# A change to a kernel

A Trainium2 kernel in raw Bass. Each change is traced through the code before it is run; then its result is given, and at the end why.

## The inputs

From the reference program:

~~~python
kernel_name = 'mk_hybrid_d1_jaxref_r8_c690c8'
~~~

The reference program's inputs, by name, type and shape:

~~~text
L0_attn_a_x: float32 [1, 1024, 256]
L0_attn_a_Wqkv: float32 [256, 768]
L0_attn_a_Wo: float32 [256, 256]
L0_attn_b_W_c: float32 [256, 64]
L0_attn_b_W_cp: float32 [256, 192]
L0_attn_b_W_qc: float32 [192, 2048]
L0_attn_b_W_qr: float32 [192, 1024]
L0_attn_b_W_kc: float32 [64, 2048]
L0_attn_b_W_kr: float32 [256, 64]
L0_attn_b_W_v: float32 [64, 2048]
L0_attn_b_W_o: float32 [2048, 256]
L0_attn_b_W_idx: float32 [256, 1024]
L0_attn_b_W_gate: float32 [256, 8]
L0_attn_b_W_sq: float32 [128, 128]
L0_attn_b_W_sk: float32 [128, 128]
L0_attn_b_W_sv: float32 [128, 128]
L0_attn_b_W_iout: float32 [128, 256]
L0_ffn_w_fc: float32 [1024, 256]
L0_ffn_w_proj: float32 [256, 1024]
~~~

## The kernel

This version passes the check below. Parts that the changes do not touch are left out, as marked.

~~~python
from contextlib import ExitStack
import concourse.bass as bass
from concourse import mybir
from concourse.alu_op_type import AluOpType as ALU
import numpy as np
ACT = mybir.ActivationFunctionType
AX = mybir.AxisListType
F32 = mybir.dt.float32
F32R = mybir.dt.float32r
BF16 = mybir.dt.bfloat16
I32 = mybir.dt.int32
P = 128
S = 1024
D = 256
NT = S // P
KO = D // P
NH = 16
# ... lines 18 to 20 left out
BANK = 512
QL, KVL = 192, 64
QL2 = QL - P
# ... lines 24 to 28 left out
class Stage:
    def __init__(self, ctx, nc, name):
        self.ctx, self.nc, self.name, self.made = ctx, nc, name, {}
    def __call__(self, what):
        if what not in self.made:
            self.made[what] = self.ctx.enter_context(self.nc.semaphore(f"{self.name}_{what}"))
# ... lines 35 to 59 left out
def project_a(nc, ctx, k, io):
    s = Stage(ctx, nc, "pa")
    jobs = [(what, g, h) for what in ("k", "q") for h in range(2) for g in range(4)]
# ... lines 63 to 66 left out
    with nc.Block() as block:
        @block.sync
        def _(sp):
            x = io["L0_attn_a_x"].rearrange("a (t p) d -> p (a t) d", p=P)
            sp.dma_start(k.x[:, 0:NT // 2, :], x[:, 0:NT // 2, :]).then_inc(s("x_first"), 16)
            sp.dma_start(k.x[:, NT // 2:NT, :], x[:, NT // 2:NT, :]).then_inc(s("x_second"), 16)
            sp.dma_start(k.w_fc[:, :, :], io["L0_ffn_w_fc"].rearrange("(t p) n -> p t n", p=P)).then_inc(s("w_ffn"), 16)
            sp.dma_start(k.w_pr[:, :, :], io["L0_ffn_w_proj"].rearrange("(t p) n -> p t n", p=P)).then_inc(s("w_ffn"), 16)
            sp.dma_start(k.mask[:, :], io["mask"]).then_inc(s("mask"), 16)
            sp.dma_start(k.sel_f[:, :, :], io["sel"]).then_inc(s("sel"), 16)
            sp.wait_ge(s("wo_zero"), 1)
            for j in range(4):
                src = io["L0_attn_a_Wo"].rearrange("(g j d) n -> j d g n", j=4, d=HD)[j]
                sp.dma_start(k.w_o[32 * j:32 * j + HD, :, :], src).then_inc(s("w_o"), 16)
            sp.wait_ge(s("w_o"), 16 * 4)
# ... lines 82 to 90 left out
        def _(pe):
# ... lines 92 to 103 left out
            pe.wait_ge(s("ident"), 16)
# ... lines 105 to 107 left out
            for n, (what, g, half) in enumerate(jobs):
                w = k.wk2 if what == "k" else k.wq2
                if n == 4:
                    for t in range(4, NT):
                        turn_x(t)
                    pe.wait_ge(s("xT"), NT)
                if n < 4:
                    pe.wait_ge(s("xT"), 4)
                else:
                    pe.wait_ge(s("hi"), n - 3)
                    pe.wait_ge(s("lo"), n - 3)
# ... lines 119 to 137 left out
        def _(act):
            act.dma_start(k.ident[:, :], io["ident"]).then_inc(s("ident"), 16)
            act.dma_start(k.w_qkv[:, :, :], io["L0_attn_a_Wqkv"].rearrange("(a p) n -> p a n", p=P)).then_inc(s("w_qkv"), 16)
            act.dma_start(k.cols[:, :], io["cols"]).then_inc(s("cols"), 16)
# ... lines 142 to 148 left out
            def out_x(t):
                act.wait_ge(s("turned"), t + 1 if t < 4 else (t | 1) + 1)
                act.activation(k.xT[:, :, t * P:(t + 1) * P], turned_x(t).rearrange("p (a n) -> p a n", a=KO),
                               ACT.Copy).then_inc(s("xT"), 1)
            for t in range(4):
                out_x(t)
            for n, (what, g, half) in enumerate(jobs):
# ... lines 156 to 159 left out
                sl = slice(half * BANK, (half + 1) * BANK)
                if what == "k":
                    if n >= 2:
                        act.wait_ge(s("lo"), n - 1)
                    act.activation(k.khi[:, n % 2, :], k.ps[:, n % 4, :], ACT.Copy).then_inc(s("hi"), 1)
                else:
                    act.activation(k.qhi[:, g, sl], k.ps[:, n % 4, :], ACT.Copy, scale=float(HD) ** -0.5).then_inc(s("hi"), 1)
# ... lines 167 to 176 left out
        def _(dve):
            c = Chain(dve, s("dve"))
            def ternarise(n):
                flat = weights[n][:, :, :].rearrange("p a b -> p (a b)")
                c.step(dve.tensor_scalar(k.tmp2k[:, :], flat, k.nthr[:, n:n + 1], None, ALU.is_lt))
                dve.scalar_tensor_tensor(out=flat, in0=flat, scalar=k.thr[:, n:n + 1], in1=k.tmp2k[:, :],
                                         op0=ALU.is_gt, op1=ALU.subtract).then_inc(s("tern"), 1)
                dve.wait_ge(s("tern"), n + 1)
            for half, loaded in enumerate(("x_first", "x_second")):
                ts = slice(half * NT // 2, (half + 1) * NT // 2)
                dve.wait_ge(s(loaded), 16)
# ... lines 188 to 190 left out
                for t in range(ts.start, ts.stop):
                    dve.tensor_scalar(k.xn[:, t, :], k.x[:, t, :], k.mv[:, t, 0:1], k.rstd[:, t:t + 1],
                                      ALU.subtract, ALU.mult).then_inc(s("xn"), 1)
            dve.wait_ge(s("cols"), 16)
            dve.wait_ge(s("w_ffn"), 32)
            for n, (what, g, half) in enumerate(jobs):
# ... lines 197 to 201 left out
                sl = slice(half * BANK, (half + 1) * BANK)
                if what == "k":
                    hi = k.khi[:, n % 2, :].bitcast(F32)
                    c.step(dve.tensor_scalar(k.tmp512[:, :], hi, k.cols[:, 1:2], None, ALU.mult))
                    dve.scalar_tensor_tensor(out=k.khl[:, g, sl], in0=k.ps[:, n % 4, :], scalar=k.cols[:, 0:1],
                                             in1=k.tmp512[:, :], op0=ALU.mult, op1=ALU.add).then_inc(s("lo"), 1)
                    dve.wait_ge(s("lo"), n + 1)
                else:
                    dve.scalar_tensor_tensor(out=k.qlo[:, g, sl], in0=k.ps[:, n % 4, :], scalar=float(HD) ** -0.5,
                                             in1=k.qhi[:, g, sl].bitcast(F32), op0=ALU.mult, op1=ALU.subtract).then_inc(s("lo"), 1)
# ... lines 212 to 220 left out
            dve.wait_ge(s("ident"), 16)
            c.step(dve.tensor_copy(k.ident_bf[:, :], k.ident[:, :]))
            c.step(dve.tensor_copy(k.mask_bf[:, :], k.mask[:, :]))
def attention(nc, ctx, k, name, hu, passes, value, width, lag_short, pool_unit=None, extra=None):
# ... lines 225 to 247 left out
    def probs_of(i, c0, c1):
        at = (first_ch[i] % 6) * BANK
# ... lines 250 to 368 left out
def attend_a(nc, ctx, k):
    def masked(pool, s, u, g, qt):
        for part, q in enumerate((k.qhi, k.qlo)):
            src = q[:, g, qt * P:(qt + 1) * P].bitcast(F32).unsqueeze(1).broadcast_to([P, 4, P])
            row = k.cols[:, 4:8].unsqueeze(2).broadcast_to([P, 4, P])
            pool.tensor_tensor(k.qm[:, u % 2, part, :, :], src, row, ALU.mult).then_inc(s("q_masked"), 1)
# ... lines 375 to 378 left out
def finish_attention(nc, ctx, k, name, ng, sel, row=None):
    s = Stage(ctx, nc, name)
    parts = [(half, g) for half in range(2) for g in range(ng)]
    def of(n):
        half, g = parts[n]
# ... lines 384 to 386 left out
    def lo(eng, n, sem):
        g, sl = of(n)
        eng.wait_ge(s("o_hi"), n + 1)
        eng.tensor_tensor(k.o_lo[:, g, sl], k.oT[:, g, sl], k.o_hi[:, g, sl].bitcast(F32), ALU.subtract).then_inc(s(sem), 1)
    with nc.Block() as block:
        @block.tensor
        def _(pe):
            def spread_product(n):
                g, sl = of(n)
                if n >= 4:
                    pe.wait_ge(s("o_norm"), n - 3)
                pe.matmul(k.ps[:, n % 4, :], sel[:, g, :], k.rT[:, sl], start=True, stop=True).then_inc(s("spread"), 1)
# ... lines 399 to 410 left out
            if row is not None:
                pe.matmul(k.ps[:, 7, 0:D], k.ones[0:1, :], row, start=True, stop=True).then_inc(s("row"), 1)
            pe.wait_ge(s("parts"), 1)
# ... lines 414 to 427 left out
        def _(act):
            act.activation(k.wo_hi[:, :, :], k.w_out[:, :, :], ACT.Copy).then_inc(s("w_hi"), 1)
            if row is not None:
                act.wait_ge(s("row"), 1)
                act.activation(k.row_all[:, :], k.ps[:, 7, 0:D], ACT.Copy).then_inc(s("row_out"), 1)
            act.wait_ge(s("rT"), 1)
            act.activation(k.rT[:, :], k.ps[0:96, 6, :].bitcast(BF16), ACT.Copy).then_inc(s("rT_out"), 1)
            for n in range(len(parts)):
                g, sl = of(n)
                act.wait_ge(s("o_norm"), n + 1)
                act.activation(k.o_hi[:, g, sl], k.oT[:, g, sl], ACT.Copy).then_inc(s("o_hi"), 1)
# ... lines 439 to 447 left out
        def _(dve):
            c = Chain(dve, s("dve"))
            def normalise(n):
                g, sl = of(n)
# ... lines 452 to 458 left out
            def add(t):
                dve.wait_ge(s("proj"), t + 1)
                dve.tensor_tensor(k.x[:, t, :], k.ps[:, 4 + t % 2, 0:D], k.x[:, t, :], ALU.add).then_inc(s("x_new"), 1)
# ... lines 462 to 465 left out
            for part in range(3):
                r = k.r3[:, :, 32 * part:32 * part + NH]
                if part == 2:
                    dve.tensor_copy(r, k.den[:, :, :]).then_inc(s("parts"), 1)
# ... lines 470 to 473 left out
            dve.tensor_tensor(k.wo_lo[:, :, :], k.w_out[:, :, :], k.wo_hi[:, :, :].bitcast(F32), ALU.subtract).then_inc(s("w_lo"), 1)
# ... lines 475 to 487 left out
def ffn(nc, ctx, k, name, out=None, beside=None):
# ... lines 489 to 497 left out
    with nc.Block() as block:
        @block.tensor
        def _(pe):
            def turn(n, src, w):
                if n >= 3:
                    pe.wait_ge(s("hi"), n - 2)
                    pe.wait_ge(s("lo"), n - 2)
# ... lines 505 to 507 left out
            def fc(t):
                pe.wait_ge(s("hi"), x_turn(t) + 1)
                pe.wait_ge(s("lo"), x_turn(t) + 1)
                if t >= 2:
                    pe.wait_ge(s("gelu"), t - 1)
                for n in range(2):
                    for m, (part, a) in enumerate([(part, a) for part in range(2) for a in range(KO)]):
                        ins = pe.matmul(k.ps[:, 2 * (t % 2) + n, :], k.xqT[:, t % 3, part, a, :],
                                        k.t_fc[:, a, n * BANK:(n + 1) * BANK], start=(m == 0), stop=(m == 2 * KO - 1))
                ins.then_inc(s("fc"), 1)
            def proj(t):
                pe.wait_ge(s("hi"), hidden_turn(t) + 2)
                pe.wait_ge(s("lo"), hidden_turn(t) + 2)
                if t >= 1:
                    pe.wait_ge(s("o_raw"), t)
                for f in range(FO):
                    for part in range(2):
                        ins = pe.matmul(k.ps[:, 7, 0:D], k.hT[:, t % 2, part, f, :], k.t_pr[:, f, :],
                                        start=(f == 0 and part == 0), stop=(f == FO - 1 and part == 1))
                ins.then_inc(s("proj"), 1)
            for t in range(NT + 3):
                if 1 <= t < NT + 1:
                    fc(t - 1)
                if t < NT:
# ... lines 532 to 535 left out
                    turn(x_turn(t), k.xn[:, t, :], KO)
                if 2 <= t < NT + 2:
                    pe.wait_ge(s("h_clip"), t - 1)
                    for c in range(2):
                        turn(hidden_turn(t - 2) + c, k.hc[:, (t - 2) % 2, c * BANK:(c + 1) * BANK], 4)
# ... lines 541 to 543 left out
        def _(act):
# ... lines 545 to 548 left out
            for t in range(NT + 4):
                if t >= 4:
                    act.wait_ge(s("proj"), t - 3)
                    act.activation(k.o_raw[:, t - 4, :], k.ps[:, 7, 0:D], ACT.Copy).then_inc(s("o_raw"), 1)
                if t < NT:
                    if t >= 3:
                        act.wait_ge(s("fc"), t - 2)
                    hi(x_turn(t), k.xqT[:, t % 3], KO, 0)
# ... lines 557 to 583 left out
        def _(pool):
            for t in range(2, NT + 1):
                if t < NT:
                    pool.tensor_scalar(k.xn[:, t, :], k.x[:, t, :], k.mv[:, t, 0:1], None, ALU.subtract).then_inc(s("x_centred"), 1)
# ... lines 588 to 594 left out
        def _(dve):
            c = Chain(dve, s("dve"))
            def x_all(t):
                xc = k.xn[:, t, :]
                c.step(dve.tensor_scalar(xc, k.x[:, t, :], k.mv[:, t, 0:1], None, ALU.subtract))
# ... lines 600 to 613 left out
            def lo(n, buf, w, b0):
                dve.wait_ge(s("hi"), n + 1)
                dve.tensor_tensor(dst(buf, 1, w, b0), k.ps[:, 4 + n % 3, 0:w * P], dst(buf, 0, w, b0).bitcast(F32),
                                  ALU.subtract).then_inc(s("lo"), 1)
            x_all(0)
            x_all(1)
            for t in range(NT + 2):
                if t < NT:
                    lo(x_turn(t), k.xqT[:, t % 3], KO, 0)
# ... lines 623 to 629 left out
                if t >= 2:
                    for n, buf, b0 in chunks(t - 2):
                        lo(n, buf, 4, b0)
# ... lines 633 to 641 left out
        if beside is not None:
            @block.sync
            def _(sp):
                beside.sync(sp)
        if out is not None:
            @block.sync
            def _(sp):
                for t in range(NT):
                    sp.wait_ge(s("x_new"), t + 1)
                    sp.dma_start(out[0, t * P:(t + 1) * P, :], k.x[:, t, :]).then_inc(s("stored"), 16)
                sp.wait_ge(s("stored"), 16 * NT)
class LoadB:
    def __init__(self, ctx, nc, k, io):
        self.s, self.k, self.io = Stage(ctx, nc, "lb"), k, io
# ... lines 656 to 679 stand in the diff
def prepare_b(nc, ctx, k, io):
    s = Stage(ctx, nc, "pb")
    J = IH * TOPK
    order = ([("w", h) for h in range(8)] + [("a", 0), ("a", 1)] + [("x", t) for t in range(NT)]
             + [("sparse", 1), ("k", 0), ("k", 1), ("cp", 0), ("sparse", 2), ("cp", 1), ("sparse", 3), ("cp", 2)]
             + [("sparse", 4), ("cp", 3), ("sparse", 5), ("vo", 0), ("sparse", 6)]
             + [("vo", n) for n in range(1, 4)] + [("sparse", 7), ("w", 8), ("w", 9), ("sparse", 8), ("w", 10)]
             + [("w", 11), ("sparse", 9), ("w", 12), ("w", 13), ("w", 14), ("w", 15), ("sparse", 10), ("c", 0), ("a", 2)]
# ... lines 688 to 693 stand in the diff
        @block.sync
        def _(sp):
            for dst, src in ((k.w_gate[:, :, :], io["L0_attn_b_W_gate"].rearrange("(a p) n -> p a n", p=P)),
                             (k.small[:, :], io["small"])):
                sp.dma_start(dst, src).then_inc(s("gate_loaded"), 16)
            for dst, src in ((k.w_idx[:, :, :], io["L0_attn_b_W_idx"].rearrange("(a p) n -> p a n", p=P)),
                             (k.w_s[:, 0, :], io["L0_attn_b_W_sq"]), (k.w_s[:, 1, :], io["L0_attn_b_W_sk"]),
                             (k.w_s[:, 2, :], io["L0_attn_b_W_sv"]), (k.w_s[:, 3, :], io["L0_attn_b_W_iout"][:, 0:DV])):
                sp.dma_start(dst, src).then_inc(s("sparse_loaded"), 16)
            sp.wait_ge(s("job_out"), at[("k", 1)] + 1)
            sp.dma_start(k.kswp[KVL:KVL + 32, :], k.kraw[KVL + 32:P, :]).then_inc(s("swapped"), 16)
            sp.dma_start(k.kswp[KVL + 32:P, :], k.kraw[KVL:KVL + 32, :]).then_inc(s("swapped"), 16)
            sp.wait_ge(s("swapped"), 32)
        @block.tensor
        def _(pe):
            def done(name):
                pe.wait_ge(s("job_out"), at[name] + 1)
            def sparse(n):
                if n == 1:
                    done(("x", NT - 1))
                    pe.wait_ge(s("gate_loaded"), 16 * 2)
                    for half in range(2):
                        for a in range(KO):
                            ins = pe.matmul(k.ps[0:IH, 6 + half, :], k.w_gate[:, a, :], k.xT[:, a, half * BANK:(half + 1) * BANK],
                                            start=(a == 0), stop=(a == KO - 1))
# ... lines 719 to 721 left out
                elif n == 3:
                    pe.wait_ge(s("v_onehot"), NT)
                    for a in range(KO):
# ... lines 725 to 727 left out
                elif n == 4:
                    pe.wait_ge(s("sparse_loaded"), 16 * 5)
                    pe.wait_ge(s("v_xsel"), 1)
                    for h in range(IH):
                        for a in range(KO):
                            ins = pe.matmul(ps6[:, h * TOPK:(h + 1) * TOPK], k.w_idx[:, a, h * P:(h + 1) * P],
                                            k.xsel[:, a, h * TOPK:(h + 1) * TOPK], start=(a == 0), stop=(a == KO - 1))
# ... lines 735 to 751 left out
                else:
                    pe.wait_ge(s("v_io"), 1)
                    for h in range(NH):
                        ins = pe.matmul(ps6[0:1, 0:D], k.chain[:, 16 + h // 2:17 + h // 2], k.w_ob[:, h, :],
                                        start=(h == 0), stop=(h == NH - 1))
                ins.then_inc(s("sparse"), 1)
            def job(n, what, i):
# ... lines 759 to 764 stand in the diff
                        ins = pe.transpose(b[:, a * P:(a + 1) * P], k.xn[:, i, a * P:(a + 1) * P], k.ident[:, :])
                elif what == "w":
# ... lines 767 to 793 stand in the diff
                    for t in range(NT):
                        ins = pe.transpose(b[:, t * KVL:(t + 1) * KVL], k.kraw[0:KVL, t * P:(t + 1) * P], k.ident[0:KVL, 0:KVL])
                ins.then_inc(s("job"), 1)
            for what, i in order:
                if what == "sparse":
                    sparse(i)
                else:
                    job(at[(what, i)], what, i)
        @block.scalar
        def _(act):
            for n, (what, i) in enumerate(jobs):
                b = k.ps[:, n % 6, :]
                half = slice((i % 2) * BANK, (i % 2 + 1) * BANK)
# ... lines 807 to 820 stand in the diff
                    parts = [(k.c_tok[:, :, :].rearrange("p t n -> p (t n)"), b)]
                if (what, i) == ("vo", 1):
                    act.wait_ge(s("v_smax"), 1)
                    act.activation(k.sprob[:, :], k.sprob[:, :], ACT.Exp, bias=k.scol[0:J, 0:1], accum_out=k.scol[0:J, 1:2])\
                        .then_inc(s("exp"), 1)
                if (what, i) == ("w", 8):
                    act.wait_ge(s("key"), 2)
                    act.activation(k.k_hi[:, :], k.key[:, :], ACT.Copy).then_inc(s("khi"), 1)
                act.wait_ge(s("job"), n + 1)
                for o, a in parts:
                    ins = act.activation(o, a, ACT.Copy)
                ins.then_inc(s("job_out"), 1)
        @block.vector
        def _(dve):
# ... lines 835 to 846 stand in the diff
            c.step(dve.max_index(k.top_at[:, :], k.top[:, :], k.gT[:, :]))
            c.step(dve.tensor_copy(k.top[:, :], k.top_at[:, :]))
            dve.tensor_tensor(k.bd[:, :, :], k.top[:, :].unsqueeze(1).broadcast_to([IH, IH, TOPK]),
                              eye8.unsqueeze(2).broadcast_to([IH, IH, TOPK]), ALU.mult).then_inc(s("v_index"), 1)
# ... lines 851 to 853 left out
            dve.wait_ge(s("job_out"), at[("k", 1)] + 1)
            dve.tensor_tensor(k.key[:, :], k.kraw[:, :], k.cos[:, :], ALU.mult).then_inc(s("key"), 1)
            sparse_done(3)
            dve.tensor_copy(k.xsel[:, :, :].rearrange("p a b -> p (a b)"), ps7[:, 0:KO * J]).then_inc(s("v_xsel"), 1)
            dve.wait_ge(s("swapped"), 32)
            c.step(dve.tensor_tensor(k.kswp[KVL:P, :], k.kswp[KVL:P, :], k.sin[KVL:P, :], ALU.mult))
            sparse_done(4)
            dve.tensor_copy(k.sel[:, :], ps6[:, 0:J]).then_inc(s("v_sel"), 1)
            dve.wait_ge(s("key"), 1)
            dve.tensor_tensor(k.key[KVL:P, :], k.key[KVL:P, :], k.kswp[KVL:P, :], ALU.add).then_inc(s("key"), 1)
# ... lines 864 to 869 stand in the diff
            dve.tensor_reduce(k.scol[0:J, 0:1], k.sprob[:, :], AX.X, ALU.max, negate=True).then_inc(s("v_smax"), 1)
            dve.wait_ge(s("exp"), 1)
            c.step(dve.reciprocal(k.scol[0:J, 2:3], k.scol[0:J, 1:2]))
            dve.tensor_scalar(k.sprob[:, :], k.sprob[:, :], k.scol[0:J, 2:3], None, ALU.mult).then_inc(s("v_prob"), 1)
# ... lines 874 to 876 left out
            dve.tensor_copy(k.chain[:, 8:8 + IH], ps6[:, 0:IH]).then_inc(s("v_m"), 1)
            sparse_done(9)
            dve.tensor_copy(k.chain[:, 16:16 + IH], ps7[:, 0:IH]).then_inc(s("v_io"), 1)
            dve.wait_ge(s("khi"), 1)
# ... lines 881 to 886 stand in the diff
    SPLIT_AT = (12, 15)
    PER = 2 * NT
    FIRST = ((0, 0), (1, 0), (0, 1), (1, 1))
    def __init__(self, k):
        self.k = k
    def bind(self, s, steps, units):
        self.s, self.pairs = s, NH // 2
    def work(self, i):
        p, at = divmod(i, self.PER)
        if p + 1 >= self.pairs:
            return [], []
        return ([4 * (p + 1) + m for m, x in enumerate(self.HALF_AT if p else self.HALF_AT_0) if x == at],
                [2 * (p + 1) + m for m, x in enumerate(self.SPLIT_AT) if x == at])
    def bank(self, m):
        return self.k.ps[:, m if m < 4 else 7, :]
    def part(self, m):
        return self.FIRST[m] if m < 4 else divmod(m, 2)
    def product(self, pe, m):
        k, s, (h, half) = self.k, self.s, self.part(m)
        if m >= 5:
# ... lines 907 to 914 stand in the diff
        dve.wait_ge(s("q_prod"), m + 1)
        if h >= 2:
            dve.wait_ge(s("q_hi"), h - 1)
            dve.wait_ge(s("q_lo"), h - 1)
        dve.wait_ge(s("q_raw"), m + 1)
        dve.tensor_tensor(k.q1[:, h % 2, sl], self.bank(m), k.cos[:, sl], ALU.mult).then_inc(s("q_cos"), 1)
    def raw(self, act, m):
        k, s, (h, half) = self.k, self.s, self.part(m)
        act.wait_ge(s("q_prod"), m + 1)
        if h >= 2:
            act.wait_ge(s("q_swap0" if h % 2 == 0 else "q_swap1"), 32 * (h // 2))
        act.activation(k.qraw[KVL:P, h % 2, half * BANK:(half + 1) * BANK], self.bank(m)[KVL:P, :], ACT.Copy).then_inc(s("q_raw"), 1)
    def rope_first(self, dve, m):
        k, s, (h, half) = self.k, self.s, self.FIRST[m]
        sl = slice(half * BANK, (half + 1) * BANK)
# ... lines 930 to 933 left out
        w = k.swp[KVL:P, h, sl]
        dve.tensor_tensor(w, w, k.sin[KVL:P, sl], ALU.mult).then_inc(s("q_sin_dve"), 1)
        dve.wait_ge(s("q_sin_dve"), m + 1)
        dve.wait_ge(s("q_cos"), m + 1)
        q = k.q1[KVL:P, h, sl]
        dve.tensor_tensor(q, q, w, ALU.add).then_inc(s("q_rope_first" if half == 0 else "q_rope_dve"), 1)
    def hi_first(self, act, m):
        k, s, (h, half) = self.k, self.s, self.FIRST[m]
        sl = slice(half * BANK, (half + 1) * BANK)
        act.wait_ge(s("q_rope_first" if half == 0 else "q_rope_dve"), h + 1)
        act.wait_ge(s("q_cos"), m + 1)
        act.activation(k.q_hl[:, 0, h, 0, sl], k.q1[:, h, sl], ACT.Copy).then_inc(s("q_hi_first" if half == 0 else "q_hi"), 1)
    def lo_first(self, dve, m):
        k, s, (h, half) = self.k, self.s, self.FIRST[m]
        sl = slice(half * BANK, (half + 1) * BANK)
        dve.wait_ge(s("q_hi_first" if half == 0 else "q_hi"), h + 1)
        dve.wait_ge(s("q_rope_first" if half == 0 else "q_rope_dve"), h + 1)
        dve.tensor_tensor(k.q_hl[:, 0, h, 1, sl], k.q1[:, h, sl], k.q_hl[:, 0, h, 0, sl].bitcast(F32), ALU.subtract)\
            .then_inc(s("q_lo_first" if half == 0 else "q_lo"), 1)
    def rope(self, pool, h):
        k, s = self.k, self.s
        pool.wait_ge(s("q_swap0" if h % 2 == 0 else "q_swap1"), 32 * (h // 2 + 1))
        w = k.swp[KVL:P, h % 2, :]
        pool.tensor_tensor(w, w, k.sin[KVL:P, :], ALU.mult).then_inc(s("q_sin"), 1)
        pool.wait_ge(s("q_sin"), h - 1)
        pool.wait_ge(s("q_cos"), 2 * h + 2)
        q = k.q1[KVL:P, h % 2, :]
# ... lines 961 to 973 left out
    def lo(self, dve, h):
        k, s = self.k, self.s
        dve.wait_ge(s("q_hi"), h + 1)
        self.roped(dve, h)
        if h >= 4:
            dve.wait_ge(s("scores"), self.PER * (h // 2 - 1))
        dve.tensor_tensor(k.q_hl[:, (h // 2) % 2, h % 2, 1, :], k.q1[:, h % 2, :],
                          k.q_hl[:, (h // 2) % 2, h % 2, 0, :].bitcast(F32), ALU.subtract).then_inc(s("q_lo"), 1)
# ... lines 982 to 996 left out
    def pe(self, pe, i):
        for m in self.work(i)[0]:
            self.product(pe, m)
        p, at = divmod(i, self.PER)
# ... lines 1001 to 1006 left out
        if p > 0 and at < 2:
            pe.wait_ge(self.s("q_hi"), 2 * p + at + 1)
            pe.wait_ge(self.s("q_lo"), 2 * p + at + 1)
    def dve(self, dve, i):
# ... lines 1011 to 1016 left out
        for h in self.work(i)[1]:
            self.lo(dve, h)
# ... lines 1019 to 1025 left out
    def pool(self, pool):
        for h in range(2, NH):
            self.rope(pool, h)
    def sync(self, sp):
        k, s = self.k, self.s
        for m, (h, half) in enumerate(self.FIRST):
            sl = slice(half * BANK, (half + 1) * BANK)
            sp.wait_ge(s("q_raw"), m + 1)
            sem = s(f"q_swap_first{h}" if half == 0 else f"q_swap{h}")
            sp.dma_start(k.swp[KVL:KVL + 32, h, sl], k.qraw[KVL + 32:P, h, sl]).then_inc(sem, 16)
            sp.dma_start(k.swp[KVL + 32:P, h, sl], k.qraw[KVL:KVL + 32, h, sl]).then_inc(sem, 16)
        for h in range(2, NH):
            sp.wait_ge(s("q_raw"), 2 * h + 2)
            self.roped(sp, h - 2)
            sem = s("q_swap0" if h % 2 == 0 else "q_swap1")
            sp.dma_start(k.swp[KVL:KVL + 32, h % 2, :], k.qraw[KVL + 32:P, h % 2, :]).then_inc(sem, 16)
            sp.dma_start(k.swp[KVL + 32:P, h % 2, :], k.qraw[KVL:KVL + 32, h % 2, :]).then_inc(sem, 16)
def attend_b(nc, ctx, k):
    def passes(i, u, j, qt):
        q = [k.q_hl[:, (u // NT) % 2, j, part, qt * P:(qt + 1) * P] for part in range(2)]
        return [(q[0], k.k_hi), (q[0], k.k_lo), (q[1], k.k_hi)]
    attention(nc, ctx, k, "ab", 2, passes, lambda b, h: k.c_tok[:, b, :], KVL, 2, extra=QueriesB(k))
def build(nc, io, out):
    with ExitStack() as ctx:
        k = Tensors()
        def sb(name, shape, dt=F32, c=ctx):
            t = c.enter_context(nc.sbuf_tensor(name, shape, dt))
            return t
        k.ps = ctx.enter_context(nc.psum_tensor("banks", [P, 8, BANK], F32))
        k.x = sb("x", [P, NT, D])
        k.xn = sb("xn", [P, NT, D])
        k.t_fc = sb("t_fc", [P, KO, FF], F32R)
        k.t_pr = sb("t_pr", [P, FO, D], F32R)
        k.ident = sb("ident", [P, P])
        k.ident_bf = sb("ident_bf", [P, P], BF16)
        k.mask_bf = sb("mask_bf", [P, P], BF16)
        k.cols = sb("cols", [P, 8])
# ... lines 1063 to 1068 left out
        k.nmax = sb("nmax", [P, NT, NH])
        k.den = sb("den", [P, NT, NH])
        k.r3 = sb("r3", [P, NT, 96], BF16)
        k.rT = sb("rT", [96, S], BF16)
        k.sel_bf = sb("sel_bf", [96, 12, P], BF16)
        with ExitStack() as a:
            k.w_o = sb("w_o_a", [P, 4, D], F32, a)
            k.v_a = sb("v_a", [P, NT, NH, 32], F32, a)
            k.qhi = sb("qhi", [P, 4, S], F32R, a)
            k.qlo = sb("qlo", [P, 4, S], F32R, a)
            k.khl = sb("khl", [P, 4, S], F32R, a)
            with ExitStack() as w:
                k.mask = sb("mask", [P, P], F32, w)
                k.sel_f = sb("sel_f", [96, 12, P], F32, w)
                k.w_qkv = sb("w_qkv", [P, KO, 3 * D], F32, w)
                k.wq2 = sb("wq2", [P, KO, NH, 2, HD], F32, w)
                k.wk2 = sb("wk2", [P, KO, NH, 2, HD], F32, w)
                k.w_fc = sb("w_fc", [P, FO, D], F32, w)
                k.w_pr = sb("w_pr", [P, KO, FF], F32, w)
                k.tmp2k = sb("tmp2k", [P, 2 * S], F32, w)
                k.tern_in = lambda n, b: (k.w_fc[:, 4 * (n % 2) + b, (n // 2) * P:(n // 2 + 1) * P] if n < 4 else
                                          k.w_pr[:, b % 2, (2 * (n - 4) + b // 2) * P:(2 * (n - 4) + b // 2 + 1) * P])
                k.tern_out = lambda n: (k.t_fc[:, n // 2, BANK * (n % 2):BANK * (n % 2 + 1)] if n < 4 else
                                        k.t_pr[:, 2 * (n - 4):2 * (n - 4) + 2, :].rearrange("p a b -> p (a b)"))
                k.xT = sb("xT_a", [P, KO, S], F32, w)
                k.khi = sb("khi", [P, 2, BANK], F32R, w)
                k.tmp512 = sb("tmp512", [P, BANK], F32, w)
                project_a(nc, ctx, k, io)
            k.oT = sb("oT_a", [P, 4, S], F32, a)
            with ExitStack() as w:
                k.qm = sb("qm", [P, 2, 2, 4, P], F32R, w)
                k.prob = sb("prob_a", [P, 3, S], F32, w)
                k.pT = sb("pT_a", [P, 2, 4, S], F32, w)
                attend_a(nc, ctx, k)
            k.w_out = k.w_o
            k.o_hi, k.o_lo = sb("o_hi_a", [P, 4, S], F32R, a), sb("o_lo_a", [P, 4, S], F32R, a)
# ... lines 1105 to 1114 stand in the diff
            with ExitStack() as w:
# ... lines 1116 to 1122 stand in the diff
                    k.w_qr = sb("w_qr", [P, 2, NH * DR], F32, f)
                    alloc_ffn(k, lambda n, sh, dt=F32: sb(n + "_1", sh, dt, f))
# ... lines 1125 to 1131 stand in the diff
                k.small = sb("small", [P, 24 + J], F32, w)
                k.gT, k.top, k.top_at = sb("gT", [IH, S], F32, w), sb("top", [IH, 8], F32, w), sb("top_at", [IH, 8], mybir.dt.uint32, w)
                k.bd, k.onehot, k.xsel = sb("bd", [IH, IH, TOPK], F32, w), sb("onehot", [P, NT, J], F32, w), sb("xsel", [P, KO, J], F32, w)
                k.sel, k.sqk, k.sv = sb("sel", [P, J], F32, w), sb("sqk", [P, 2 * J], F32, w), sb("sv", [J, P], F32, w)
                k.sprob, k.scol, k.chain = sb("sprob", [J, J], F32, w), sb("scol", [P, 4], F32, w), sb("chain", [P, 24], F32, w)
                prepare_b(nc, ctx, k, io)
            k.qraw = k.xn[:, :, :].rearrange("p a b -> p (a b)").rearrange("p (a b) -> p a b", a=2)
            k.oT = sb("oT_b", [P, NH // 2, S], F32, b)
            with ExitStack() as w:
                k.swp = sb("swp", [P, 2, S], F32, w)
                k.q1 = sb("q1", [P, 2, S], F32, w)
                k.q_hl = sb("q_hl", [P, 2, 2, 2, S], F32R, w)
                k.prob = sb("prob_b", [P, 3, S], F32, w)
                k.pT = sb("pT_b", [P, 2, 2, S], F32, w)
                attend_b(nc, ctx, k)
# ... lines 1147 to 1153 stand in the diff
            ffn(nc, ctx, k, "f2", out)
def alloc_ffn(k, sb):
    k.xqT = sb("xqT", [P, 3, 2, KO, P], F32R)
    k.h = sb("h", [P, 2, FF])
    k.hc = sb("hc", [P, 2, FF])
    k.hT = sb("hT", [P, 2, 2, FO, P], F32R)
    k.o_raw = sb("o_raw", [P, NT, D])
    k.nmean, k.hsum, k.hsq = (sb(n, [P, NT]) for n in ("nmean", "hsum", "hsq"))
    k.xbig, k.warm = sb("xbig", [P, NT, 2]), sb("warm", [P, 1])
def constants():
    c = {"ident": np.eye(P, dtype=np.float32)}
    q, kk = np.arange(P)[:, None], np.arange(P)[None, :]
    c["mask"] = np.where(kk > q, np.float32(-1e30), np.float32(0)).astype(np.float32)
    cols = np.zeros((P, 8), np.float32)
    odd = (np.arange(P) // HD) % 2
    cols[:, 0], cols[:, 1] = odd, 1 - 2 * odd
    for j in range(4):
        cols[32 * j:32 * j + 32, 4 + j] = 1
    c["cols"] = cols
    sel = np.zeros((96, 12, P), np.float32)
    for part in range(3):
        for h in range(NH):
            sel[32 * part + h, h // 4, 32 * (h % 4):32 * (h % 4) + 32] = 1
            sel[32 * part + h, 4 + h // 2, KVL * (h % 2):KVL * (h % 2 + 1)] = 1
    c["sel"] = sel
    inv = 1.0 / 10000.0 ** (np.arange(0, DR, 2)[:DR // 2].astype(np.float32) / DR)
    freqs = np.outer(np.arange(S, dtype=np.float32), inv)
    root = (DK + DR) ** -0.25
    cos, sin = np.cos(freqs).T, np.sin(freqs).T
    c["cos"] = (np.concatenate([np.ones((KVL, S)), cos, cos]) * root).astype(np.float32)
    c["sin"] = (np.concatenate([np.zeros((KVL, S)), -sin, sin]) * root).astype(np.float32)
# ... lines 1185 to 1188 left out
    small[:, 16:24] = np.arange(S).reshape(NT, P).T
# ... lines 1190 to 1193 left out
_INS = ["L0_attn_a_x", "L0_attn_a_Wqkv", "L0_attn_a_Wo", "L0_attn_b_W_c", "L0_attn_b_W_cp", "L0_attn_b_W_qc",
        "L0_attn_b_W_qr", "L0_attn_b_W_kc", "L0_attn_b_W_kr", "L0_attn_b_W_v", "L0_attn_b_W_o", "L0_attn_b_W_idx",
        "L0_attn_b_W_gate", "L0_attn_b_W_sq", "L0_attn_b_W_sk", "L0_attn_b_W_sv", "L0_attn_b_W_iout",
        "L0_ffn_w_fc", "L0_ffn_w_proj"]
def kernel(**inputs):
# ... lines 1199 to 1203 left out
    arrays, io = {}, {}
    for name, a in [(n, _np.ascontiguousarray(inputs[n])) for n in _INS] + list(constants().items()):
        arrays[f"in_{name}"] = a
        io[name] = nc.dram_tensor(f"in_{name}", a.shape, _mybir.dt.from_np(a.dtype), kind="ExternalInput").ap()
    out = nc.dram_tensor("out", (1, S, D), F32, kind="ExternalOutput").ap()
    build(nc, io, out)
    r = _run(nc, [arrays], core_ids=[0])
    return r.results[0]["out"]
~~~

## The check

Each version is built for the chip and then run in the instruction-level simulator with its race detector on. The run must end, and the outputs must be finite and agree with the reference within bounds. A version can fail by a data race, a semaphore race, a deadlock, NaN or inf, wrong values, a read of memory that it has not written, or a refusal by the build. The simulator fills memory that was never written with NaN and refuses most reads of bytes that still belong to an earlier tile.

## Change 1, to the kernel above

~~~diff
--- before.py
+++ after.py
@@ -656,24 +656,29 @@
     def sync(self, sp):
         k, io = self.k, self.io
         for dst, src in ((k.w_qr[:, 0, :], io["L0_attn_b_W_qr"][0:P]), (k.w_qr[0:QL2, 1, :], io["L0_attn_b_W_qr"][P:QL]),
+                         (k.w_qr[QL2:P, 1, :], io["L0_attn_b_W_qr"][P:QL]),
                          (k.w_kr[:, :, :], io["L0_attn_b_W_kr"].rearrange("(a p) n -> p a n", p=P))):
             sp.dma_start(dst, src).then_inc(self.s("rope_loaded"), 16)
         for dst, src in ((k.w_qc[:, 0, :], io["L0_attn_b_W_qc"][0:P]), (k.w_qc[0:QL2, 1, :], io["L0_attn_b_W_qc"][P:QL]),
                          (k.w_kc[:, :], io["L0_attn_b_W_kc"]), (k.w_v[:, :], io["L0_attn_b_W_v"]),
                          (k.w_ob[:, :, :], io["L0_attn_b_W_o"].rearrange("(h p) n -> p h n", p=P)),
-                         (k.w_cp[:, :, :], io["L0_attn_b_W_cp"].rearrange("(a p) n -> p a n", p=P)),
+                         (k.w_cp[:, :, 0:QL], io["L0_attn_b_W_cp"].rearrange("(a p) n -> p a n", p=P)),
+                         (k.w_cp[:, :, QL:QL + QL2], io["L0_attn_b_W_cp"].rearrange("(a p) n -> p a n", p=P)[:, :, P:QL]),
                          (k.w_ck[:, :, 0:KVL], io["L0_attn_b_W_c"].rearrange("(a p) n -> p a n", p=P)),
                          (k.cos[:, :], io["cos"]), (k.sin[:, :], io["sin"])):
             sp.dma_start(dst, src).then_inc(self.s("loaded"), 16)
-        sp.wait_ge(self.s("loaded"), 16 * 9)
+        sp.wait_ge(self.s("loaded"), 16 * 10)
     def gpsimd(self, pool):
         k, s = self.k, self.s
-        pool.wait_ge(s("rope_loaded"), 16 * 3)
+        pool.wait_ge(s("rope_loaded"), 16 * 4)
         for half in range(2):
-            for a, rows in ((0, P), (1, QL2)):
-                pool.tensor_copy(k.aw[0:rows, a, :, KVL + 32 * half:KVL + 32 * half + 32],
-                                 k.w_qr[0:rows, a, :].rearrange("p (h f two) -> p h f two", two=2, f=32)[:, :, :, half])\
-                    .then_inc(s("rope_cols"), 1)
+            cols = slice(KVL + 32 * half, KVL + 32 * half + 32)
+            w = [k.w_qr[:, a, :].rearrange("p (h f two) -> p h f two", two=2, f=32)[:, :, :, half] for a in range(2)]
+            pool.tensor_copy(k.aw0[:, :, cols], w[0]).then_inc(s("rope_cols"), 1)
+            pool.tensor_copy(k.aw1[:, :, cols], w[1]).then_inc(s("rope_hi"), 1)
+            pool.wait_ge(s("rope_hi"), half + 1)
+            pool.tensor_tensor(k.aw1[QL2:P, :, cols], w[1][QL2:P], k.aw1[QL2:P, :, cols].bitcast(F32), ALU.subtract)\
+                .then_inc(s("rope_lo"), 1)
             pool.tensor_copy(k.w_ck[:, :, KVL + 32 * half:KVL + 32 * half + 32],
                              k.w_kr[:, :, :].rearrange("p a (f two) -> p a f two", two=2)[:, :, :, half])\
                 .then_inc(s("rope_cols"), 1)
@@ -688,6 +693,9 @@
              + [("a", 3)] + [("vo", n) for n in range(4, 8)])
     jobs = [x for x in order if x[0] != "sparse"]
     at = {j: n for n, j in enumerate(jobs)}
+    lo_jobs = [x for x in jobs if x[0] == "a" or x in (("cp", 2), ("cp", 3))]
+    KC = QL + QL2
+    WV = KC + KVL
     eye8, mean8, tokens, block_mask = k.small[0:IH, 0:IH], k.small[0:J, 8:16], k.small[:, 16:24], k.small[0:J, 24:24 + J]
     ps6, ps7 = k.ps[:, 6, :], k.ps[:, 7, :]
     with nc.Block() as block:
@@ -759,6 +767,8 @@
                 b = k.ps[:, n % 6, :]
                 if n >= 6:
                     done(jobs[n - 6])
+                    if jobs[n - 6] in lo_jobs:
+                        pe.wait_ge(s("lo"), lo_jobs.index(jobs[n - 6]) + 1)
                 if what == "x":
                     pe.wait_ge(s("xn"), i + 1)
                     for a in range(KO):
@@ -767,27 +777,28 @@
                     cols = slice(i * P, (i + 1) * P)
                     pe.transpose(b[:, 0:P], k.w_qc[:, 0, cols], k.ident[:, :])
                     pe.transpose(b[:, P:QL], k.w_qc[0:QL2, 1, cols], k.ident[0:QL2, 0:QL2])
-                    pe.transpose(b[:, QL:QL + KVL], k.w_kc[:, cols], k.ident[0:KVL, 0:KVL])
-                    ins = pe.transpose(b[:, QL + KVL:QL + 2 * KVL], k.w_v[:, cols], k.ident[0:KVL, 0:KVL])
+                    pe.transpose(b[:, QL:KC], k.w_qc[0:QL2, 1, cols], k.ident[0:QL2, 0:QL2])
+                    pe.transpose(b[:, KC:WV], k.w_kc[:, cols], k.ident[0:KVL, 0:KVL])
+                    ins = pe.transpose(b[:, WV:WV + KVL], k.w_v[:, cols], k.ident[0:KVL, 0:KVL])
                 elif what == "k":
                     done(("x", NT - 1))
                     for a in range(KO):
                         ins = pe.matmul(b, k.w_ck[:, a, :], k.xT[:, a, i * BANK:(i + 1) * BANK], start=(a == 0), stop=(a == KO - 1))
                 elif what == "cp":
                     for a in range(KO):
-                        w = k.w_cp[:, a, 0:P] if i < 2 else k.w_cp[:, a, P:QL]
-                        ins = pe.matmul(b if i < 2 else b[0:QL2, :], w, k.xT[:, a, (i % 2) * BANK:(i % 2 + 1) * BANK],
+                        w = k.w_cp[:, a, 0:P] if i < 2 else k.w_cp[:, a, P:QL + QL2]
+                        ins = pe.matmul(b, w, k.xT[:, a, (i % 2) * BANK:(i % 2 + 1) * BANK],
                                         start=(a == 0), stop=(a == KO - 1))
                 elif what == "a":
                     done(("w", 4 * i + 3))
                     for h in range(4):
-                        for part, rows in ((0, P), (1, QL2)):
+                        for part in range(2):
                             w = k.wT[:, (4 * i + h) % 8, :]
-                            ins = pe.matmul(b[0:rows, part * D + h * KVL:part * D + (h + 1) * KVL],
-                                            w[:, part * P:part * P + rows], w[:, QL:QL + KVL], start=True, stop=True)
+                            ins = pe.matmul(b[:, part * D + h * KVL:part * D + (h + 1) * KVL],
+                                            w[:, part * P:(part + 1) * P], w[:, KC:WV], start=True, stop=True)
                 elif what == "vo":
                     for j in range(2):
-                        ins = pe.matmul(b[KVL * j:KVL * (j + 1), 0:D], k.wT[:, (2 * i + j) % 8, QL + KVL:QL + 2 * KVL],
+                        ins = pe.matmul(b[KVL * j:KVL * (j + 1), 0:D], k.wT[:, (2 * i + j) % 8, WV:WV + KVL],
                                         k.w_ob[:, 2 * i + j, :], start=True, stop=True)
                 else:
                     done(("k", 1))
@@ -807,14 +818,14 @@
                 if what == "x":
                     parts = [(k.xT[:, :, i * P:(i + 1) * P], b[:, 0:D].rearrange("p (a n) -> p a n", a=KO))]
                 elif what == "w":
-                    parts = [(k.wT[:, i % 8, :], b[:, 0:QL + 2 * KVL])]
+                    parts = [(k.wT[:, i % 8, :], b[:, 0:WV + KVL])]
                 elif what == "k":
                     parts = [(k.kraw[:, half], b)]
                 elif what == "cp":
-                    parts = [(k.cpT[:, 0, half], b)] if i < 2 else [(k.cpT[0:QL2, 1, half], b[0:QL2, :])]
+                    parts = [(k.cp0[:, half] if i < 2 else k.cp1[:, half], b)]
                 elif what == "a":
-                    parts = [(k.aw[:, 0, 4 * i:4 * i + 4, 0:KVL], b[:, 0:D].rearrange("p (h n) -> p h n", h=4)),
-                             (k.aw[0:QL2, 1, 4 * i:4 * i + 4, 0:KVL], b[0:QL2, D:2 * D].rearrange("p (h n) -> p h n", h=4))]
+                    parts = [(w[:, 4 * i:4 * i + 4, 0:KVL], b[:, part * D:(part + 1) * D].rearrange("p (h n) -> p h n", h=4))
+                             for part, w in enumerate((k.aw0, k.aw1))]
                 elif what == "vo":
                     parts = [(k.w_vo[:, i, :], b[:, 0:D])]
                 else:
@@ -835,12 +846,25 @@
             c = Chain(dve, s("dve"))
             def sparse_done(n):
                 dve.wait_ge(s("sparse"), n)
+            def lo(name):
+                what, i = name
+                b = k.ps[:, at[name] % 6, :]
+                dve.wait_ge(s("job_out"), at[name] + 1)
+                if what == "cp":
+                    half = slice((i - 2) * BANK, (i - 1) * BANK)
+                    ins = dve.tensor_tensor(k.cp1_lo[0:QL2, half], b[0:QL2, :], k.cp1[0:QL2, half].bitcast(F32), ALU.subtract)
+                else:
+                    w = k.aw1[QL2:P, 4 * i:4 * i + 4, 0:KVL]
+                    ins = dve.tensor_tensor(w, b[QL2:P, D:2 * D].rearrange("p (h n) -> p h n", h=4), w.bitcast(F32), ALU.subtract)
+                ins.then_inc(s("lo"), 1)
             layer_stats(dve, c, k, k.x, range(NT))
             c.step(dve.tensor_scalar(k.var[:, :], k.mv[:, :, 1], 1e-5, None, ALU.add))
             rsqrt(dve, c, k.rstd[:, :], k.tmp8[:, :], k.var[:, :])
             for t in range(NT):
                 dve.tensor_scalar(k.xn[:, t, :], k.x[:, t, :], k.mv[:, t, 0:1], k.rstd[:, t:t + 1],
                                   ALU.subtract, ALU.mult).then_inc(s("xn"), 1)
+            lo(("a", 0))
+            lo(("a", 1))
             sparse_done(1)
             c.step(dve.tensor_copy(k.gT[:, :], k.ps[0:IH, 6:8, :].rearrange("p a b -> p (a b)")))
             c.step(dve.max(k.top[:, :], k.gT[:, :]))
@@ -864,6 +888,8 @@
             sparse_done(5)
             dve.tensor_copy(k.sqk[:, :], ps7[:, 0:2 * J]).then_inc(s("v_qkv"), 1)
             dve.tensor_copy(k.sv[:, :], ps7[0:J, 2 * J:2 * J + P]).then_inc(s("v_qkv"), 1)
+            lo(("cp", 2))
+            lo(("cp", 3))
             sparse_done(6)
             c.step(dve.scalar_tensor_tensor(out=k.sprob[:, :], in0=ps6[0:J, 0:J], scalar=float(P) ** -0.5, in1=block_mask,
                                             op0=ALU.mult, op1=ALU.add))
@@ -881,6 +907,8 @@
             c.step(dve.tensor_tensor(k.k_lo[:, :], k.key[:, :], k.k_hi[:, :].bitcast(F32), ALU.subtract))
             sparse_done(10)
             c.step(dve.tensor_copy(k.row[:, :], ps6[0:1, 0:D]))
+            lo(("a", 2))
+            lo(("a", 3))
 class QueriesB:
     HALF_AT = (0, 3, 6, 9)
     HALF_AT_0 = (3, 5, 7, 9)
@@ -907,8 +935,9 @@
             pe.wait_ge(s("q_raw"), m)
             pe.wait_ge(s("q_cos"), m)
         sl = slice(half * BANK, (half + 1) * BANK)
-        pe.matmul(self.bank(m), k.aw[:, 0, h, :], k.cpT[:, 0, sl], start=True, stop=False)
-        pe.matmul(self.bank(m), k.aw[0:QL2, 1, h, :], k.cpT[0:QL2, 1, sl], start=False, stop=True).then_inc(s("q_prod"), 1)
+        pe.matmul(self.bank(m), k.aw0[:, h, :], k.cp0[:, sl], start=True, stop=False)
+        pe.matmul(self.bank(m), k.aw1[:, h, :], k.cp1[:, sl], start=False, stop=False)
+        pe.matmul(self.bank(m), k.aw1[0:QL2, h, :], k.cp1_lo[0:QL2, sl], start=False, stop=True).then_inc(s("q_prod"), 1)
     def cosine(self, dve, m):
         k, s, (h, half) = self.k, self.s, self.part(m)
         sl = slice(half * BANK, (half + 1) * BANK)
@@ -1105,10 +1134,11 @@
             k.wo_hi, k.wo_lo = sb("wo_hi_a", [P, 4, D], F32R, a), sb("wo_lo_a", [P, 4, D], F32R, a)
             finish_attention(nc, ctx, k, "fa", 4, k.sel_bf[:, 0:4, :])
         with ExitStack() as b:
-            k.aw = sb("aw", [P, 2, NH, P], F32, b)
+            k.aw0, k.aw1 = sb("aw0", [P, NH, P], F32, b), sb("aw1", [P, NH, P], F32R, b)
             k.w_vo = sb("w_vo", [P, NH // 2, D], F32, b)
-            k.cpT = sb("cpT", [P, 2, S], F32, b)
-            k.k_hi, k.k_lo = sb("k_hi", [P, S], F32R, b), sb("k_lo", [P, S], F32R, b)
+            k.cp0, k.cp1, k.cp1_lo = sb("cp0", [P, S], F32, b), sb("cp1", [P, S], F32R, b), sb("cp1_lo", [P, S], F32R, b)
+            k.k_hl = sb("k_hl", [P, 2, S], F32R, b)
+            k.k_hi, k.k_lo = k.k_hl[:, 0, :], k.k_hl[:, 1, :]
             k.c_tok = sb("c_tok", [P, NT, KVL], F32, b)
             k.cos, k.sin = sb("cos", [P, S], F32, b), sb("sin", [P, S], F32, b)
             k.row = sb("row", [1, D], F32, b)
@@ -1116,7 +1146,7 @@
                 k.w_ob = sb("w_ob", [P, NH, D], F32, w)
                 k.w_qc = sb("w_qc", [P, 2, NH * DK], F32, w)
                 k.w_kc, k.w_v = sb("w_kc", [KVL, NH * DK], F32, w), sb("w_v", [KVL, NH * DV], F32, w)
-                k.w_cp = sb("w_cp", [P, KO, QL], F32, w)
+                k.w_cp = sb("w_cp", [P, KO, QL + QL2], F32, w)
                 k.w_ck = sb("w_ck", [P, KO, P], F32, w)
                 k.w_kr = sb("w_kr", [P, KO, DR], F32, w)
                 with ExitStack() as f:
@@ -1125,7 +1155,7 @@
                     ffn(nc, ctx, k, "f1", beside=LoadB(ctx, nc, k, io))
                 J = IH * TOPK
                 k.xT = sb("xT_b", [P, KO, S], F32, w)
-                k.wT = sb("wT", [P, 8, QL + 2 * KVL], F32, w)
+                k.wT = sb("wT", [P, 8, QL + QL2 + 2 * KVL], F32, w)
                 k.kraw, k.key, k.kswp = (sb(n, [P, S], F32, w) for n in ("kraw", "key", "kswp"))
                 k.w_gate, k.w_idx, k.w_s = (sb("w_gate", [P, KO, IH], F32, w), sb("w_idx", [P, KO, IH * P], F32, w),
                                             sb("w_s", [P, 4, P], F32, w))
@@ -1147,7 +1177,8 @@
             k.w_out = k.w_vo
             k.o_hi, k.o_lo = sb("o_hi_b", [P, 8, S], F32R, b), sb("o_lo_b", [P, 8, S], F32R, b)
             k.row_all = sb("row_all", [P, D], F32, b)
-            k.wo_hi, k.wo_lo = sb("wo_hi_b", [P, 8, D], F32R, b), sb("wo_lo_b", [P, 8, D], F32R, b)
+            k.wo_hi = sb("wo_hi_b", [P, 8, D], F32R, b)
+            k.wo_lo = k.k_hl[:, :, :].rearrange("p a b -> p (a b)").rearrange("p (a b) -> p a b", a=8)
             finish_attention(nc, ctx, k, "fb", NH // 2, k.sel_bf[:, 4:12, :], row=k.row[:, :])
         with ExitStack() as f:
             alloc_ffn(k, lambda n, sh, dt=F32: sb(n + "_2", sh, dt, f))
~~~

### Trace

1. Hunks in order.
- LoadB.sync: new DMA into `w_qr[64:128,1]`; `w_cp` loaded in two DMAs, columns 0:192 and 192:256; `loaded` wait 144 to 160.
- LoadB.gpsimd: `rope_loaded` wait 48 to 64; rope columns go to `aw0`, `aw1`; new `rope_hi`, `rope_lo`; in-place subtract on `aw1[64:128]`.
- prepare_b: `lo_jobs`, KC=256, WV=320.
- PE job: extra wait on `lo`.
- PE w, cp, a, vo: five transposes, new columns, 128 output rows.
- ACT parts: `wT` 384 wide, `cp0`, `cp1`, `aw0`, `aw1`.
- DVE: `lo()` defined, six calls in three hunks; reads banks, writes `cp1_lo`, `aw1`.
- QueriesB.product: three matmuls.
- build: new tensors, `k_hl`, wider `w_cp` and `wT`, `wo_lo` as a view of `k_hl`.

2. DMA counts. The rope group has 4 DMAs: 64 matches `16 * 4`. The second group has w_qc twice, w_kc, w_v, w_ob, w_cp twice, w_ck, cos, sin: 10, matching `16 * 10`. Each wait is the full total. Shapes: `w_qr[64:128,1]` takes 64 source rows 128:192; `w_cp[:,:,192:256]` takes source columns 128:192. The two `w_cp` destinations are disjoint. No printed line waits on `rope_loaded` except Pool.

3. Pool. Does the subtract read `aw1` before the copy lands? `pool.wait_ge(s("rope_hi"), half + 1)` stands between: value 1 for half 0, 2 for half 1, incremented only by that copy. Half 1 works on columns 96:128, half 0 on 64:96, so no overlap. The following `w_ck` copy touches other tensors. Both subtract inputs start at partition 64. `rope_cols` now totals 4 instead of 6; no printed line waits on it, and a hidden wait for 6 cannot be confirmed from the listing. The printed LoadB functions end without such a wait, and prepare_b is a later block. `w_qr[:,1]` is now written on all 128 partitions, so `w[1]` reads nothing unwritten.

4. Job numbers. w0..7 are 0..7, a0=8, a1=9, x0..7 are 10..17, k0=18, k1=19, cp0..3 are 20..23, vo0..3 are 24..27, w8..15 are 28..35, c0=36, a2=37, a3=38, vo4..7 are 39..42. `lo_jobs` = a0, a1, cp2, cp3, a2, a3, at banks 2, 3, 4, 5, 1, 2. The DVE calls come in that same order, and only DVE increments `lo`, so value i+1 means entry i is done.

5. Bank reuse. Job 14 reuses bank 2 and waits `lo`>=1; job 15 waits 2; job 28 (bank 4) waits 3; job 29 waits 4. Jobs 43 and 44 do not exist, so banks 1 and 2 are next written in attend_b, a later block. Could ACT and DVE meet on a bank? `dve.wait_ge(s("job_out"), at[name] + 1)` comes after ACT's last copy of that job; for an "a" job that last copy is the one into `aw1` from columns 256:512, exactly what `lo` reads. The `aw0` copy before it reads the same bank, other columns, and sits earlier on ACT's strict FIFO queue (the Trainium skill, PSUM page, on engine queues); both are reads.

6. Deadlock test, first pair. DVE issues eight `xn` increments, then waits `job_out`>=9. Jobs 0..9 need only earlier `job_out` values, not DVE. So lo a0, a1 complete and jobs 14, 15 proceed; `sparse_done(1)` follows x7.
Second pair: after `sparse_done(5)`, DVE waits `job_out`>=23 and 24. PE issued cp2 before sparse 4 and cp3 before sparse 5. ACT's extra waits sit at ("vo",1), job 25, and ("w",8), job 28, both later than 23. Then `v_smax` follows sparse 6, which PE issues after vo0. Job 28 waits `lo`>=3, given before `v_smax`. No cycle.
Last pair: after `sparse_done(10)` DVE waits 38 and 39; PE runs c0, a2, a3 without DVE help, as jobs 31, 32 are not in `lo_jobs`.

7. `wT` reuse. ACT overwrites slot 0 at job 28; readers a0 (8) and vo0 (24) precede job 28 on PE and ACT waits `job`>=29. Job 35 overwrites slot 7, read by vo3 (27). The w job fills bank columns 0:128, 128:192, 192:256, 256:320, 320:384, all copied; 384 fits in 512. The vo slice `WV:WV+KVL` = 320:384 is the `w_v` transpose; `KC:WV` is `w_kc`.

8. Values. Job a, part 1: stationary columns 128:256 hold the last 64 rows of W_qc twice, so both partition halves of the output agree. ACT writes the rounded value to all of `aw1`; `lo` replaces partitions 64:128 by exact minus rounded. Pool does the same for columns 64:128. cp2, cp3 use `w_cp[:,a,128:256]`, duplicated likewise, so `cp1` holds the high part on both halves. Product: `aw1`·`cp1` = (hi + lo)·cp_hi; `aw1[0:64]`·`cp1_lo[0:64]` = hi·cp_lo; only lo·lo is dropped. Output columns: part 1, h=3 ends at 256+256=512. Each a matmul has start and stop, nothing accumulates. The product group has one start, all three writing 128 partitions by 512 columns.

9. Writers before readers. `aw0`, `aw1` columns 0:64 for heads 0..15 come from a0..a3; columns 64:128 from Pool in the f1 block. `cp1_lo` is written and read on partitions 0:64 only, both halves. All product reads lie in the attend_b block. In `lo`, one input is PSUM and one SBUF, legal for DVE. The in-place write of `w` is the same range as its input. Successive `lo` calls touch different heads or halves.

10. Legality. The product group mixes one F32 matmul with two F32R matmuls, each with matching operand types; the Trainium skill does not say that this is refused. The third has 64 contraction rows beginning at partition 0 for both operands and follows full-height matmuls into the same bank; its rows overlap theirs, as with the removed line. `wo_lo` views 2048 elements as [8,256], F32R; DVE writes it whole in finish_attention before `w_lo`, after attend_b's last read of `k_hi`, `k_lo`.

11. Space. `aw` unchanged at 16 KiB; cp tensors 8 to 12 KiB; `w_cp` +512 B; `wT` +2 KiB. At finish_attention: +4 KiB −8 KiB, a net fall. At f1, with NH·DK = 2048: base about 38.5 KiB printed, block b 16+8+12+8+2+8+1 = 55, w tensors 16+16+8+8+2+1+0.5 = 51.5, `w_qr` 8, FFN 6+8+8+16+8 = 46: about 199.5 KiB plus the tensors of lines 1063 to 1068, which are left out. The total cannot be closed against about 208 KiB. prepare_b: 145 + 8+12+12+8+2+2, `gT` 4 and small ones, near 196. attend_b: 93.5+32+68, near 194.

12. Weighing. No printed line shows an unordered access, a cycle or an unwritten read. The riskiest new access is DVE's read of a job bank with the in-place update of `aw1[64:128]`, closed by the `job_out` wait before it and `pe.wait_ge(s("lo"), ...)` before reuse. The open risks are space at f1 and the mixed-type group, both build refusals. The forecast is a pass.

Verdict before the run: it passes the check (chance of passing: 72 in 100).

### Result

The version failed with a data race.

~~~text
RaceCondition: Serialization hazard (Pool instruction with Q7 core 0 reading SBUF partitions 64-79 then Pool instruction with Q7 core 4 reading SBUF partitions 64-79): the earlier instruction is Pool instruction #94 and engine Pool is only synchronized with Pool instructions through #93 when the current instruction issues; two Q7 cores both reading, or both writing, the same 16 SBUF partitions at the same time can corrupt data and hang the Pool engine (seen on trn2 hardware). Make the Pool engine wait for the earlier instruction's completion before it issues the current one.
Earlier instruction:
I-5086 :  PL TensorTensor wait:S[lb_rope_hi]>=1 out=[dt.float32r@aw1_set+131136:[[2048, 64], [128, 16], [1, 32]]] in=[dt.float32@w_qr_set+132096:[[2048, 64], [2, 512]], dt.float32@aw1_set+131136:[[2048, 64], [128, 16], [1, 32]]] op=AluOpType.subtract  update:S[lb_rope_lo]++1
Current instruction:
I-5087 :  PL TensorCopy out=[dt.float32@w_ck_set+64:[[256, 128], [128, 2], [1, 32]]] in=[dt.float32@w_kr_set:[[128, 128], [2, 64]]]  update:S[lb_rope_cols]++1
~~~

## Trying a fix

The message pairs the subtract I-5086, Pool instruction #94, with the `w_ck` copy I-5087. Cores count from an operand's start partition. The subtract starts at `QL2` = 64, so core 0 serves partitions 64-79. The copy starts at partition 0, so core 4 serves them. The wait for `rope_hi` >= 1 covers instructions through #93 only, so both cores may read those 16 partitions together; different tensors do not help. The line set off by the change is the `pool.tensor_tensor` on `aw1[QL2:P]`. A repair can make Pool wait for it before the full-height copy. In half 1 the same pair recurs, so the count is `half + 1`. Moving the copy earlier would only expose half 1's `aw0` copy. `QueriesB.rope` keeps one start, 64, in its printed Pool instructions.

~~~diff
--- before.py
+++ after.py
@@ -680,4 +680,5 @@
             pool.tensor_tensor(k.aw1[QL2:P, :, cols], w[1][QL2:P], k.aw1[QL2:P, :, cols].bitcast(F32), ALU.subtract)\
                 .then_inc(s("rope_lo"), 1)
+            pool.wait_ge(s("rope_lo"), half + 1)
             pool.tensor_copy(k.w_ck[:, :, KVL + 32 * half:KVL + 32 * half + 32],
                              k.w_kr[:, :, :].rearrange("p a (f two) -> p a f two", two=2)[:, :, :, half])\
~~~

Each subtract raises `rope_lo` once, giving 1 and 2 for the two halves, so the waits can be met and no later Pool instruction overlaps a subtract. Before each subtract the `rope_hi` wait already covers the full-height copies. No tensor or semaphore is added. What remains is a fault hidden behind the first one: the `lo` calls in `prepare_b`, the mixed F32 and F32R product group, or left-out lines. The printed counts and bank orders there agree, so a pass is likely. Chance of passing: 85 in 100.

The patched version passed the check.

The pass confirms that the missing wait was the fault the run stopped on, and the check found no second fault behind it; the patched version was not run on a chip. The patch cures by real ordering: Pool starts nothing after a subtract until that subtract completes. It gives up the overlap of the subtract with the `w_ck` copy and no part of the change. The printed code shows no other place to mend.

## Why change 1 failed

The deciding rule comes from the message: cores must not both read, or both write, the same partitions at once, whatever the tensors. The Trainium skill, GPSIMD Engine Reference, agrees that consecutive Pool instructions are no barrier between cores. In the passing kernel the printed Pool instructions around this copy started at partition 0, so each partition kept one core. The message reports corruption and hangs on trn2.

The trace in hindsight. Step 3 went wrong: "The following `w_ck` copy touches other tensors." The sentence is true, but the step took it that disjoint tensors make two Pool instructions safe without a wait. Its next sentence noted that the subtract's inputs start at partition 64 and drew nothing from it. The code also showed a new semaphore, `rope_lo`, that is incremented and never awaited.

Step 12's "No printed line shows an unordered access" is false for this pair, and its list of open risks, both build refusals, left this race out. Its claim that DVE's read of a job bank is the riskiest new access is false too. Step 2's counts 64 and 160 hold, as do the job and bank numbers of steps 4 and 5. Step 11's totals for f1, prepare_b and attend_b are too low: the printed base tensors come to about 40.5 KiB, not 38.5, and the inner tensors of attend_b (`swp`, `q1`, `q_hl`, `prob`, `pT`) to 76 KiB, not 68. That slip has no part in the failure. The two build risks did not arise: the failing version reached the simulator, and the patched version, which adds one wait, passed.

To carry over. When a change adds a GpSimd compute instruction whose operands start at a different partition from those of its Pool neighbours, compare it with the Pool instructions before and after it by start partition and partition range, not by tensor. Where two of them let different cores read, or different cores write, the same partitions, look for a wait between them that covers the completion of the earlier one. Operands that start at the same partition keep one core to each partition and need no wait for this hazard.
